# A change to a kernel

A Trainium2 kernel in raw Bass. Each change is traced through the code before it is run; then its result is given, and at the end why.

## The inputs

From the reference program:

~~~python
kernel_name = 'mk_prb_d1_jaxref_r8_756402'
_drawn_inputs = setup_inputs
def setup_inputs(seed: int=0):
    np.random.seed(seed)
    _w = jnp.asarray
    def _L0_attn_setup():
        import jax, jax.numpy as jnp
        import numpy as np
        HEADS = 16
        KV_HEADS = 8
        DIMS = 64
        IN_DIMS = 128
        B, S = (2, 256)
        def rope(x):
            seq_len, dim = (x.shape[-2], x.shape[-1])
            thetas = 1.0 / 1250 ** (jnp.arange(0, dim, 2) / dim)
            ang = jnp.arange(1, seq_len + 1)[:, None] * thetas[None, :]
            cos, sin = (jnp.cos(ang), jnp.sin(ang))
            xe, xo = (x[..., ::2], x[..., 1::2])
            real = xe * cos - xo * sin
            imag = xe * sin + xo * cos
            return jnp.stack([real, imag], axis=-1).reshape(x.shape)
        key = jax.random.key(seed)
        k1, k2, k3, k4, k5 = jax.random.split(key, 5)
        q = jax.random.normal(k1, (B, S, IN_DIMS), dtype=jnp.float32)
        sd = 1.0 / np.sqrt(IN_DIMS)
        Wq = jax.random.normal(k2, (IN_DIMS, HEADS * DIMS), dtype=jnp.float32) * sd
        Wk = jax.random.normal(k3, (IN_DIMS, KV_HEADS * DIMS), dtype=jnp.float32) * sd
        Wv = jax.random.normal(k4, (IN_DIMS, KV_HEADS * DIMS), dtype=jnp.float32) * sd
        Wo = jax.random.normal(k5, (HEADS * DIMS, IN_DIMS), dtype=jnp.float32) / np.sqrt(HEADS * DIMS)
        return {'q': q, 'Wq': Wq, 'Wk': Wk, 'Wv': Wv, 'Wo': Wo}
    _L0_attn_in = _L0_attn_setup()
    def _L0_ffn_setup():
        import jax, jax.numpy as jnp
        import numpy as np
        DIM = 128
        HIDDEN = 384
        SCALE = 1.0 / 127.0
        def _dequant(w_int, dtype):
            return w_int.astype(dtype) * jnp.asarray(SCALE, dtype)
        key = jax.random.key(seed)
        k_x, k_g, k_u, k_d = jax.random.split(key, 4)
        x = jax.random.normal(k_x, (4, 256, DIM), dtype=jnp.float32)
        w_gate = jax.random.randint(k_g, (HIDDEN, DIM), -127, 128, dtype=jnp.int32)
        w_up = jax.random.randint(k_u, (HIDDEN, DIM), -127, 128, dtype=jnp.int32)
        w_down = jax.random.randint(k_d, (DIM, HIDDEN), -127, 128, dtype=jnp.int32)
        return {'x': x, 'w_gate': w_gate, 'w_up': w_up, 'w_down': w_down}
    _L0_ffn_in = _L0_ffn_setup()
    _d = {'L0_attn_q': _L0_attn_in['q'], 'L0_attn_Wq': _L0_attn_in['Wq'], 'L0_attn_Wk': _L0_attn_in['Wk'], 'L0_attn_Wv': _L0_attn_in['Wv'], 'L0_attn_Wo': _L0_attn_in['Wo'], 'L0_ffn_w_gate': _L0_ffn_in['w_gate'], 'L0_ffn_w_up': _L0_ffn_in['w_up'], 'L0_ffn_w_down': _L0_ffn_in['w_down']}
    _x0 = _d['L0_attn_q']
    _d['L0_attn_q'] = jax.random.normal(jax.random.fold_in(jax.random.key(seed), 1), (4, 1024, 128), dtype=_x0.dtype)
    del _x0
    return _d
def setup_inputs(seed=0):
    import zlib
    import numpy as np
    out = dict(_drawn_inputs(seed))
    spreads = {}
    factors = {'L0_attn_Wq': 8.0, 'L0_attn_Wk': 8.0, 'L0_attn_Wv': 8.0, 'L0_attn_Wo': 8.0}
    for name, (base, spread) in spreads.items():
        noise = np.random.default_rng([zlib.crc32(name.encode()), seed]).standard_normal(out[name].shape)
        drawn = base * np.exp(spread * noise) if base else spread * noise
        out[name] = jnp.asarray(drawn.astype(out[name].dtype))
    for name, factor in factors.items():
        out[name] = (out[name] * factor).astype(out[name].dtype)
    return out
~~~

## The kernel

This version passes the check below. Parts that the changes do not touch are left out, as marked.

~~~python
import numpy as np
import concourse.bass as bass
from concourse import mybir
from contextlib import ExitStack
B, S, D = 4, 1024, 128
HEADS, DIMS = 16, 64
E = DIMS // 2
HG = 4
G = HEADS // HG
STEPS = B * G
UNITS = 2 * STEPS
HALF = S // 2
KT = S // 128
QT = HALF // 128
HID = 384
HT = HID // 128
NT = B * S // 128
SPLIT_K = 3 * E
SCORE_K = SPLIT_K + 2
RING = 4
EPS = 1e-5
TILES = HG * QT
PACKS = 2 * 13
UNITS_B = UNITS // B
CHUNKS = B * S // HALF
# ... lines 26 to 34 stand in the diff
    ["", "m pv", "", "m den_last m den_sum"],
    ["", "m pv", "", "m m"],
    ["", "m pv", "", "m transpose_den m"],
    ["", "m pv", "", "transpose_inv"],
    ["", "q0 pv", "", "q1 transpose_max"],
# ... lines 40 to 43 left out
EXP_OF = [n for h in range(HG) for n, heads in enumerate(EXPS) if h in heads]
# ... lines 45 to 47 left out
def build(nc, x, tables, w_qkv, wo_even, wo_odd, w_gu, w_down, ident_in, out):
# ... lines 49 to 51 left out
    NB = NW // 128
    xT_dram = nc.dram_tensor("xT_scratch", (128, 2, B * S), F32, kind="Internal").ap()
    w_dram = nc.dram_tensor("w_scratch", (128, G, 2, NW), F32, kind="Internal").ap()
    y_dram = nc.dram_tensor("y_scratch", (128, NT, D), F32, kind="Internal").ap()
    ctx = ExitStack()
    with ctx:
        def keep(name, shape, dt=F32, scope=ctx):
            return scope.enter_context(nc.sbuf_tensor(name, shape, dt))
        def sem(name):
            return ctx.enter_context(nc.semaphore(name))
        ident = keep("ident", [128, 128])
        ones = keep("ones", [128, E])
        w_stage = keep("w_stage", [128, 2, NB, 128], F32R)
        x_stage = keep("x_stage", [128, 2, S], F32R)
        table = keep("table", [128, 2, 4, HALF])
        rope = keep("rope", [128, 4, HALF])
        qk_stage = keep("qk_stage", [128, 4, 2, HALF], F32R)
        v_stage = keep("v_stage", [128, KT, 128])
        v_sb = [keep(f"v{n}", [128, KT, 128]) for n in range(2)]
        wo_sum = keep("wo_sum", [128, G, D])
        wo_stage = [keep(f"wo_stage{n}", [128, D]) for n in range(2)]
        row_max = keep("row_max", [128, TILES])
        max_hl = keep("max_hl", [128, 2, TILES])
        max_rows = keep("max_rows", [2 * TILES, 128])
        o_raw = keep("o_raw", [128, HALF])
        den = keep("den", [128, HALF])
        den_inv = keep("den_inv", [128, QT, HG])
        y_part = keep("y_part", [128, HALF])
        o_norm = keep("o_norm", [128, HALF])
        y_acc = keep("y_acc", [128, KT, D])
        wgu = keep("wgu", [128, 2, 2 * HT, 128], F32R)
        wdn = keep("wdn", [128, HT, D])
        qk_pack = [None, None]
        with ExitStack() as early:
            w_raw = keep("w_raw", [128, G, NB, 128], F32, early)
            wgu_int = keep("wgu_int", [128, 2 * HT, 128], I32, early)
            wdn_int = keep("wdn_int", [128, HT, D], I32, early)
        qk_pack[0] = keep("qk_pack0", [128, 2, 2, HG, HALF], F32R)
        with ExitStack() as early:
            w_split = keep("w_split", [128, G, 2, NB, 128], F32R, early)
            hidden = keep("hidden", [128, HT, HALF], F32, early)
            silu = keep("silu", [128, 2, HALF], F32, early)
            stats = keep("stats", [128, NT, 6], F32, early)
            mean_var = keep("mean_var", [128, NT, 2], F32, early)
            rstd = keep("rstd", [128, 4, NT], F32, early)
        qk_pack[1] = keep("qk_pack1", [128, 2, 2, HG, HALF], F32R)
        with ExitStack() as early:
            xT_hl = keep("xT_hl", [128, 2, B * S], F32R, early)
        prob = keep("prob", [128, RING, HG, HALF])
# ... lines 101 to 107 stand in the diff
        y_ffn = [o_raw, y_part, o_norm, den]
        bank_o = ctx.enter_context(nc.psum_tensor("bank_o", [128, 512], F32))
# ... lines 110 to 119 stand in the diff
        w_hi, w_lo, filled, gu_f, gu_hi, gu_lo, wo_done = (sem("w_hi"), sem("w_lo"), sem("filled"), sem("gu_f"),
                                                          sem("gu_hi"), sem("gu_lo"), sem("wo_done"))
        gate_ready, up_ready, silu_done, hid_done = sem("gate_ready"), sem("up_ready"), sem("silu_done"), sem("hid_done")
        down_ready, down_read, yf_done, rstd_done = sem("down_ready"), sem("down_read"), sem("yf_done"), sem("rstd_done")
        proj_ready, rope_read, rope_done, hi_done, lo_done, v_staged = (sem("proj_ready"), sem("rope_read"),
            sem("rope_done"), sem("hi_done"), sem("lo_done"), sem("v_staged"))
        max_ready, max_read, max_hi, max_lo, maxT_ready, maxT_read = (sem("max_ready"), sem("max_read"),
            sem("max_hi"), sem("max_lo"), sem("maxT_ready"), sem("maxT_read"))
        score_ready, prob_ready, pv_done, pair_done, sum_done, den_ready = (sem("score_ready"),
            sem("prob_ready"), sem("pv_done"), sem("pair_done"), sem("sum_done"), sem("den_ready"))
        o_read, den_read, denT_ready, inv_done, inv_spread, inv_ready = (sem("o_read"), sem("den_read"),
            sem("denT_ready"), sem("inv_done"), sem("inv_spread"), sem("inv_ready"))
        o_done, y_ready, y_read, y_added = sem("o_done"), sem("y_ready"), sem("y_read"), sem("y_added")
        block = ctx.enter_context(nc.Block())
        def at_least(eng, s, n):
            if isinstance(n, int) and n <= 0:
                return
            eng.wait_ge(s, n)
        def is_first(u):
            return isinstance(u, int) and u == 0
# ... lines 140 to 144 left out
        def is_second(u):
            return isinstance(u, int) and u <= 1
        def capped(n, most):
            return min(n, most) if isinstance(n, int) else n
        @block.sync
        def _(sp):
            sp.dma_start(x_all[:, 0:KT, :], x[0].rearrange("(n p) d -> p n d", p=128)).then_inc(x0_in, 16)
            sp.dma_start(ident[:], ident_in).then_inc(w_in, 16)
# ... lines 153 to 161 stand in the diff
                sp.dma_start(w_stage[:].bitcast(F32).rearrange("p a c m -> p a (c m)"),
                             w_dram[:, bass.ds(g, 1), :, :].rearrange("p g a n -> p (g a) n")).then_inc(wx_in, 16)
                sp.dma_start(x_stage[:].bitcast(F32), xT_dram[:, :, bass.ds(b * S, S)]).then_inc(wx_in, 16)
# ... lines 165 to 200 stand in the diff
            def store_out(b):
                sp.dma_start(out[bass.ds(b, 1)].rearrange("b (n p) d -> p (b n) d", p=128), y_acc[:]).then_inc(out_done, 16)
            def step(s, b, g, last_pair):
                n = g % 2
                if not (last_pair and n == 1):
                    at_least(sp, pv_done, 16 * s)
                if not last_pair:
# ... lines 208 to 210 left out
                    load_wx(nxt % G, b + nxt // G)
                    load_tables(nxt % G)
                if not (last_pair and n == 1):
                    sp.wait_ge(lo_done, 4 * s + 6)
                    sp.wait_ge(v_staged, 2 * s + 3)
                    pack_half(1 - n, 0)
                sp.dma_start(wo_stage[n][:], wo_sum[:, g, :]).then_inc(wo_in, 16)
                if not (last_pair and n == 1):
                    sp.wait_ge(v_staged, 2 * s + 4)
                    sp.wait_ge(lo_done, 4 * s + 8)
                    pack_half(1 - n, 1)
                pack_max(2 * s + 1, n, 1)
                if g == 0 and not (isinstance(b, int) and b == 0):
# ... lines 224 to 226 left out
                    sp.dma_start(y_acc[:], y_dram[:, bass.ds(b * KT, KT), :]).then_inc(y_in, 16)
                if not (last_pair and n == 1):
                    pack_max(2 * s + 2, 1 - n, 0)
            def batch(b, last):
                for g in range(G):
                    step(4 * b + g, b, g, last and g >= G - 2)
            batch(0, False)
            with sp.Fori(1, B - 1) as b:
                batch(b, False)
            batch(B - 1, True)
            sp.wait_ge(y_added, UNITS)
            store_out(B - 1)
            sp.wait_ge(out_done, 16 * B)
        @block.tensor
        def _(pe):
            mm = nc.tensor.matmul
            def project(c, w, t, s, w_from=w_stage, x_from=x_stage):
                cols = slice(t * HALF, (t + 1) * HALF)
                if w_from is w_stage:
                    pe.wait_ge(wx_in, 32 * (s - 1))
                at_least(pe, rope_read, 4 * w + c - 3)
                for n, (a, r) in enumerate(((0, 0), (1, 0), (0, 1))):
                    last = mm(scores[:, c, :], w_from[:, a, c, :], x_from[:, r, cols], start=n == 0, stop=n == 2)
                last.then_inc(proj_ready, 1)
            def project_v(w, t, w_from=w_stage, x_from=x_stage):
                for j in range(QT):
                    at = t * HALF + j * 128
                    for n, (a, r) in enumerate(((0, 0), (1, 0), (0, 1))):
                        last = mm(bank_m[:, j * 128:(j + 1) * 128], x_from[:, r, at:at + 128], w_from[:, a, 4, :],
                                  start=n == 0, stop=n == 2)
                last.then_inc(proj_ready, 1)
            def max_tile(v, m, n, t, places=2):
                at_least(pe, max_read, TILES * v + m + 1 - places)
                h = m // QT
                for c in range(2):
                    last = mm(scores[:, 2 * (m % places) + c, :], qk_pack[n][0:SPLIT_K, 0, t, h, (m % QT) * 128:(m % QT + 1) * 128],
                              qk_pack[n][0:SPLIT_K, 1, c, h, :], start=True, stop=True)
                last.then_inc(max_ready, 1)
            def transpose_max(v):
                pe.wait_ge(max_lo, v + 1)
                if is_first(v):
                    pe.wait_ge(hid_done, FF)
                nc.tensor.transpose(bank_m[0:2 * TILES, 0:128], max_hl[:].rearrange("p a m -> p (a m)"), ident[:]).then_inc(maxT_ready, 1)
            def pv(u, kt, n):
                pe.wait_ge(prob_ready, NE * (KT * u + kt + 1))
                if kt == 0:
                    at_least(pe, o_read, u)
                for h in range(HG):
                    last = mm(bank_o[h * E:(h + 1) * E, :], v_sb[n][:, kt, h * E:(h + 1) * E], prob[:, kt % RING, h, :],
                              start=kt == 0, stop=kt == KT - 1)
                last.then_inc(pv_done, 1)
            def denominators(u, t, z):
                if z == 0:
                    at_least(pe, y_read, u)
                    pe.wait_ge(v_staged, capped(u + 5, UNITS))
                else:
                    pe.wait_ge(sum_done, 5 * u + 5)
                part = prob_sum[:, t] if z == 1 else prob[:, (KT - 1) % RING]
                for h in range(HG):
                    last = mm(bank_m[h * E:(h + 1) * E, :], ones[:], part[:, h, :], start=z == 0, stop=z == 1)
                if z == 1:
                    last.then_inc(den_ready, 1)
            def transpose_den(u):
                pe.wait_ge(den_read, u + 1)
                for j in range(QT):
                    last = nc.tensor.transpose(bank_m[:, j * 128:(j + 1) * 128], den[:, j * 128:(j + 1) * 128], ident[:])
                last.then_inc(denT_ready, 1)
            def transpose_inv(u):
                pe.wait_ge(inv_spread, u + 1)
                for j in range(QT):
                    last = nc.tensor.transpose(bank_m[:, j * 128:(j + 1) * 128], den[:, j * 128:(j + 1) * 128], ident[:])
                last.then_inc(inv_ready, 1)
            def project_out(u, n, s):
                pe.wait_ge(o_done, u + 1)
                pe.wait_ge(wo_in, 16 * (s + 1))
                pe.wait_ge(v_staged, capped(u + 6, UNITS))
                for j in range(QT):
                    last = mm(bank_m[:, j * D:(j + 1) * D], o_norm[:, j * 128:(j + 1) * 128], wo_stage[n][:], start=True, stop=True)
# ... lines 305 to 315 stand in the diff
                    project(c, w, w % 2, w // 2, w_split[:, w // 2], xT_hl)
            def project_v_early(w):
                at_least(pe, v_staged, w)
                project_v(w, w % 2, w_split[:, w // 2], xT_hl)
            pe.wait_ge(w_in, 32)
            for n in range(2):
                transpose_x(n)
            pe.wait_ge(xT_hi, 2)
# ... lines 324 to 331 stand in the diff
            gate_bank = [bank_o, bank_s[:, 0, :]]
            up_bank = [bank_m, bank_s[:, 1, :]]
            down_bank = scores[:, 3, :]
            def down(n):
                pe.wait_ge(hid_done, n + 1)
                if n % HT == 0:
                    at_least(pe, down_read, n // HT)
                for j in range(QT):
# ... lines 340 to 346 stand in the diff
                pe.wait_ge(xT_lo, n // HT + 1)
                for k, (dst, q) in enumerate(((gate_bank[n % 2], n % HT), (up_bank[n % 2], HT + n % HT))):
                    if k == 0:
                        at_least(pe, silu_done, n - 1)
                    else:
                        at_least(pe, hid_done, n - 1)
                        pe.wait_ge(v_staged, half + 1)
                    for z, (a, r) in enumerate(((0, 0), (1, 0), (0, 1))):
# ... lines 355 to 363 stand in the diff
                if n > 0:
# ... lines 365 to 383 stand in the diff
                u, s = 4 * i + 2 * j + t, 2 * i + j
                v, w = u + 1, u + 4
                v_n, v_t = (j, 1) if t == 0 else (1 - j, 0)
                do_max = not (last_pair and j == 1 and t == 1)
                tiles = iter(range(TILES))
                def between_scores(what):
                    if what == "m" and do_max:
                        m = next(tiles)
                        if m < 2:
                            pe.wait_ge(rope_read, capped(4 * u + 14 + 2 * m, 4 * UNITS))
# ... lines 394 to 404 left out
                    elif what == "transpose_max" and do_max:
                        at_least(pe, o_done, u)
                        transpose_max(v)
                    elif what in ("q0", "q1", "q2", "q3") and not last_pair:
                        if what == "q0":
                            pe.wait_ge(max_read, TILES * (v + 1))
                        project(int(what[1]), w, t, s + 2)
                    elif what == "v" and not last_pair:
                        pe.wait_ge(maxT_read, v + 1)
                        project_v(w, t)
                pe.wait_ge(max_packed, 16 * u + 16)
# ... lines 416 to 422 stand in the diff
                        mm(bank_s[:, h % 2, :],
                           qk_pack[j][0:SCORE_K, 1, kt // QT, h, (kt % QT) * 128:(kt % QT + 1) * 128],
                           qk_pack[j][0:SCORE_K, 0, t, h, :], start=True, stop=True).then_inc(score_ready, 1)
                        for what in PLAN[kt][h].split():
# ... lines 427 to 430 left out
                            elif not is_first(u):
                                pv(u - 1, KT - 1, j if t == 1 else 1 - j)
# ... lines 433 to 437 left out
            pv(UNITS - 1, KT - 1, 1)
            project_out(UNITS - 2, 1, STEPS - 1)
            denominators(UNITS - 1, 1, 0)
            denominators(UNITS - 1, 1, 1)
            transpose_den(UNITS - 1)
            transpose_inv(UNITS - 1)
            project_out(UNITS - 1, 1, STEPS - 1)
# ... lines 445 to 457 stand in the diff
                at_least(act, max_packed, 16 * v)
                nc.scalar.copy(max_rows[:], bank_m[0:2 * TILES, 0:128]).then_inc(maxT_read, 1)
            def root(k):
                act.wait_ge(var_done, k + 1)
                A(rstd[:, 1, GROUPS[k]], rstd[:, 0, GROUPS[k]], ACT.Sqrt).then_inc(sqrt_done, 1)
            def round_w(g):
                nc.scalar.copy(w_split[:, g, 0], w_raw[:, g]).then_inc(w_hi, 1)
            def round_x(n):
                act.wait_ge(xT_ready, n + 1)
                nc.scalar.copy(xT_hl[:, 0, n * 512:(n + 1) * 512], where[n][:, :]).then_inc(xT_hi, 1)
            root(0)
            act.wait_ge(w_in, 32)
            round_w(0)
            for n in range(2):
                round_x(n)
            act.wait_ge(gu_f, 1)
# ... lines 474 to 483 stand in the diff
                if c < 2:
                    act.wait_ge(gu_lo, 1)
                    to = y_acc[:, c * QT:(c + 1) * QT, :].rearrange("p n d -> p (n d)")
                else:
                    act.wait_ge(wo_done, 1)
# ... lines 489 to 491 left out
                nc.scalar.copy(to, scores[:, 3, :]).then_inc(down_read, 1)
            for n in range(FF):
                act.wait_ge(gate_ready, n + 1)
                at_least(act, hid_done, n - 1)
                A(silu[:, n % 2, :], gate_bank[n % 2][:, :], ACT.Silu).then_inc(silu_done, 1)
# ... lines 497 to 507 stand in the diff
            read_maxT(0)
            read_down(CHUNKS - 1)
            def read_o(u):
                act.wait_ge(pv_done, 8 * u + 8)
                at_least(act, o_done, u)
                nc.scalar.copy(o_raw[:], bank_o[:]).then_inc(o_read, 1)
            def read_den(u):
                act.wait_ge(den_ready, u + 1)
                at_least(act, inv_ready, u)
                nc.scalar.copy(den[:], bank_m[:]).then_inc(den_read, 1)
            def read_y(u):
                act.wait_ge(y_ready, u + 1)
                at_least(act, y_added, u)
                nc.scalar.copy(y_part[:], bank_m[:]).then_inc(y_read, 1)
            def slot(i, j, t, last_pair):
# ... lines 523 to 525 left out
                for kt in range(KT):
# ... lines 527 to 533 left out
                    for n, heads in enumerate(EXPS):
                        h = heads[0]
                        act.wait_ge(score_ready, 32 * u + 4 * kt + heads[-1] + 1)
                        A(prob[:, kt % RING, h:heads[-1] + 1, :], bank_s[:, h % 2:heads[-1] % 2 + 1, :], ACT.Exp).then_inc(prob_ready, 1)
                        for what in AFTER_EXP.get((kt, n), "").split():
                            if what == "o" and not first:
                                read_o(u - 1)
                            if what == "v" and not first and staged:
                                stage_v(u + 3, 1 - t, s + 1 + t)
                            if what == "q" and staged:
                                round_hi(0, u + 3, 1 - t, s + 1 + t)
                            if what == "k" and staged:
                                round_hi(1, u + 3, 1 - t, s + 1 + t)
                            if what == "y" and not is_second(u):
                                read_y(u - 2)
                            if what == "den" and not first:
                                read_den(u - 1)
                            if what == "max" and not (last_pair and j == 1 and t == 1):
                                read_maxT(u + 1)
            def body(i, last_pair):
                for j in range(2):
                    for t in range(2):
                        slot(i, j, t, last_pair)
            pairs_of_steps(act, body)
            read_o(UNITS - 1)
            read_y(UNITS - 2)
            read_den(UNITS - 1)
            read_y(UNITS - 1)
        @block.vector
        def _(dve):
            V = nc.vector
            def rotate(w, t, s, pair_of=None):
                at_least(dve, lo_done, 2 * w)
                dve.wait_ge(table_in, 16 * (s + 1))
                for c in range(4):
                    if pair_of is not None and c == PAIR_AFTER:
                        pair_sum(pair_of)
                    dve.wait_ge(proj_ready, 5 * w + c + 1)
                    V.tensor_tensor(rope[:, c, :], scores[:, c, :], table[:, t, c, :], ALU.mult).then_inc(rope_read, 1)
                for k in range(2):
                    dve.wait_ge(rope_read, 4 * w + 2 * k + 2)
                    V.tensor_tensor(rope[:, 2 * k, :], rope[:, 2 * k, :], rope[:, 2 * k + 1, :], ALU.add).then_inc(rope_done, 1)
            def reduce_tile(v, m, places=2):
                dve.wait_ge(max_ready, TILES * v + m + 1)
                at = 2 * (m % places)
                V.tensor_reduce(row_max[:, m:m + 1], scores[:, at:at + 2, :].rearrange("p c k -> p (c k)"),
                                axis=AX.X, op=ALU.max).then_inc(max_read, 1)
            def split_max(v):
                dve.wait_ge(max_read, TILES * v + TILES)
                at_least(dve, maxT_ready, v)
                V.tensor_copy(max_hl[:, 0, :].bitcast(F32R), row_max[:]).then_inc(max_hi, 1)
                dve.wait_ge(max_hi, v + 1)
                V.tensor_tensor(max_hl[:, 1, :], row_max[:], max_hl[:, 0, :], ALU.subtract).then_inc(max_lo, 1)
            V.memset(ones[:], 1.0).then_inc(filled, 1)
            def statistics(k):
                tiles = GROUPS[k]
                for n in range(tiles.start, tiles.stop):
                    V.bn_stats(stats[:, n, :], x_all[:, n, :]).then_inc(stats_done, 1)
                for n in range(tiles.start, tiles.stop):
                    dve.wait_ge(stats_done, n + 1)
                    V.bn_aggr(mean_var[:, n, :], stats[:, n, :]).then_inc(aggr_done, 1)
                dve.wait_ge(aggr_done, tiles.stop)
                V.tensor_scalar(rstd[:, 0, tiles], mean_var[:, tiles, 1], EPS, None, ALU.add).then_inc(var_done, 1)
                dve.wait_ge(sqrt_done, k + 1)
                V.reciprocal(rstd[:, 2, tiles], rstd[:, 1, tiles]).then_inc(newton, 1)
                dve.wait_ge(newton, 4 * k + 1)
                V.tensor_tensor(rstd[:, 3, tiles], rstd[:, 2, tiles], rstd[:, 2, tiles], ALU.mult).then_inc(newton, 1)
                dve.wait_ge(newton, 4 * k + 2)
                V.tensor_tensor(rstd[:, 1, tiles], rstd[:, 3, tiles], rstd[:, 0, tiles], ALU.mult).then_inc(newton, 1)
                dve.wait_ge(newton, 4 * k + 3)
# ... lines 604 to 615 stand in the diff
                V.tensor_tensor(w_split[:, g, 1], w_raw[:, g], w_split[:, g, 0].bitcast(F32), ALU.subtract).then_inc(w_lo, 1)
            def low_x(n):
                dve.wait_ge(xT_hi, n + 1)
                V.tensor_tensor(xT_hl[:, 1, n * 512:(n + 1) * 512], where[n][:, :],
                                xT_hl[:, 0, n * 512:(n + 1) * 512].bitcast(F32), ALU.subtract).then_inc(xT_lo, 1)
# ... lines 621 to 626 stand in the diff
            dve.wait_ge(ffn_in, 32)
            V.tensor_scalar(wgu_f, wgu_int[:], SCALE, None, ALU.mult).then_inc(gu_f, 1)
# ... lines 629 to 637 stand in the diff
                dve.wait_ge(silu_done, n + 1)
                dve.wait_ge(up_ready, n + 1)
                at_least(dve, down_ready, n + 1 - HT)
                V.tensor_tensor(hidden[:, n % HT, :], silu[:, n % 2, :], up_bank[n % 2][:, :], ALU.mult).then_inc(hid_done, 1)
                for _ in range(TILES_AT.get(n, 0)):
                    reduce_tile(0, tile, 1)
                    tile += 1
                if n in PROJECT_AT:
                    rotate(PROJECT_AT[n], PROJECT_AT[n] % 2, PROJECT_AT[n] // 2)
# ... lines 647 to 659 stand in the diff
                dve.wait_ge(pv_done, 8 * u + 5)
                V.tensor_tensor(prob[:, 4 % RING], prob[:, 4 % RING], prob[:, 5 % RING], ALU.add).then_inc(pair_done, 1)
            def invert(u):
                dve.wait_ge(denT_ready, u + 1)
                V.reciprocal(den_inv[:], bank_m[:].rearrange("p (j h e) -> p j h e", j=QT, h=HG)[:, :, :, 0]).then_inc(inv_done, 1)
                dve.wait_ge(inv_done, u + 1)
                V.tensor_copy(den[:].rearrange("p (j h e) -> p j h e", j=QT, h=HG),
                              den_inv[:].unsqueeze(3).to_broadcast([128, QT, HG, E])).then_inc(inv_spread, 1)
            def normalise(u):
                dve.wait_ge(inv_ready, u + 1)
                dve.wait_ge(o_read, u + 1)
                at_least(dve, y_ready, u)
                V.tensor_tensor(o_norm[:], o_raw[:], bank_m[:], ALU.mult).then_inc(o_done, 1)
            def slot(i, j, t, last_pair):
                u = 4 * i + 2 * j + t
                do_max = not (last_pair and j == 1 and t == 1)
                if do_max:
                    for m in range(TILES):
# ... lines 678 to 687 left out
                if not last_pair:
                    rotate(u + 4, t, 2 * i + j + 2, u)
# ... lines 690 to 696 left out
        @block.gpsimd
        def _(pool):
            TT = nc.gpsimd.tensor_tensor
            def split_lo(w, t):
# ... lines 701 to 708 stand in the diff
            pool.wait_ge(lo_done, 4)
            nc.gpsimd.memset(qk_pack[0][SPLIT_K:SCORE_K, 1].bitcast(F32), -1.0).then_inc(filled, 1)
            pool.wait_ge(filled, 2)
            def add_x(c):
                pool.wait_ge(down_read, c + 1)
                to = y_acc[:, c * QT:(c + 1) * QT, :].rearrange("p n d -> p (n d)") if c < 2 else y_ffn[c % 4][:]
                done = TT(to, to, x_all[:, c * QT:(c + 1) * QT, :].rearrange("p n d -> p (n d)"), ALU.add)
                if c < 2:
                    done.then_inc(y_in, 8)
                else:
                    done.then_inc(yf_done, 1)
            for c in range(CHUNKS):
                if c == 4:
                    split_lo(2, 0)
# ... lines 723 to 725 left out
            pool.wait_ge(down_ready, FF)
            pool.wait_ge(yf_done, CHUNKS - 2)
            nc.gpsimd.memset(qk_pack[1][SPLIT_K:SCORE_K, 1].bitcast(F32), -1.0).then_inc(filled, 1)
            pool.wait_ge(filled, 3)
            def add_probs(u, t):
                at_least(pool, den_ready, u - 1)
                pool.wait_ge(prob_ready, NE * (KT * u + 2))
                TT(prob_sum[:, t], prob[:, 0], prob[:, 1], ALU.add).then_inc(sum_done, 1)
                for n, kt in enumerate((2, 3, 4, 6)):
                    if kt == 4:
                        pool.wait_ge(pair_done, u + 1)
                    else:
                        pool.wait_ge(prob_ready, NE * (KT * u + kt + 1))
                    pool.wait_ge(sum_done, 5 * u + n + 1)
                    TT(prob_sum[:, t], prob_sum[:, t], prob[:, kt % RING], ALU.add).then_inc(sum_done, 1)
            def add_out(u, t, b):
                pool.wait_ge(y_read, u + 1)
                pool.wait_ge(y_in, 16 * b + 16)
                at_least(pool, y_added, u)
                y = y_acc[:, t * QT:(t + 1) * QT, :].rearrange("p n d -> p (n d)")
                TT(y, y_part[:], y, ALU.add).then_inc(y_added, 1)
            def slot(i, j, t, last_pair):
                u = 4 * i + 2 * j + t
                if not (last_pair and (j, t) != (0, 0)):
                    split_lo(u + 3, 1 - t)
# ... lines 751 to 758 left out
            add_out(UNITS - 2, 0, B - 1)
            add_out(UNITS - 1, 1, B - 1)
_INPUTS = ["x", "tables", "w_qkv", "wo_even", "wo_odd", "w_gu", "w_down", "ident_in"]
def _tables():
    f = np.float32
    def angles(dim):
        e = np.arange(0, dim, 2).astype(f) / f(dim)
        theta = f(1.0) / (np.float64(1250.0) ** e.astype(np.float64)).astype(f)
        a = (np.arange(1, S + 1).astype(f)[None, :] * theta[:, None]).astype(np.float64)
        return np.cos(a).astype(f), np.sin(a).astype(f)
    qc, qs = angles(HEADS * DIMS)
    kc, ks = angles(HEADS * E)
    p = _order().reshape(G, 128)
    half = f(0.5)
    sign = np.where(p % 2 == 0, f(-1), f(1))[:, :, None]
    t = np.stack([(qc + qs)[p] * half, (qc - qs)[p] * half, kc[p // 2], ks[p // 2] * sign], axis=2)
    t = t.reshape(G, 128, 4, 2, HALF).transpose(0, 1, 3, 2, 4)
    return np.ascontiguousarray(t.astype(f))
def _order():
    return (np.arange(HEADS)[:, None] * E + np.concatenate([np.arange(0, E, 2), np.arange(1, E, 2)])[None, :]).reshape(-1)
def kernel(**inputs):
# ... lines 780 to 784 left out
    swapped = p.reshape(HEADS, 2, E // 2)[:, ::-1].reshape(-1)
    cols = [wq[:, 2 * p], wq[:, 2 * p + 1], wk[:, p], wk[:, swapped], wv]
    w_qkv = np.stack([c.reshape(D, G, 128) for c in cols], axis=2).transpose(1, 0, 2, 3).reshape(G, D, 5 * 128)
    pairs = wo.reshape(G, 128, 2, D)
    gu = np.concatenate([np.asarray(inputs["L0_ffn_w_gate"]), np.asarray(inputs["L0_ffn_w_up"])], axis=0)
    arrays = {
        "x": x,
        "tables": _tables(),
# ... lines 793 to 795 left out
        "w_gu": np.ascontiguousarray(gu.T.reshape(D, 2 * HT, 128)),
        "w_down": np.ascontiguousarray(np.asarray(inputs["L0_ffn_w_down"]).T.reshape(HT, 128, D).transpose(1, 0, 2)),
# ... lines 798 to 801 left out
    out = nc.dram_tensor("out", (B, S, D), mybir.dt.float32, kind="ExternalOutput").ap()
# ... lines 803 to 805 left out
~~~

## The check

Each version is built for the chip and then run in the instruction-level simulator with its race detector on. The run must end, and the outputs must be finite and agree with the reference within bounds. A version can fail by a data race, a semaphore race, a deadlock, NaN or inf, wrong values, a read of memory that it has not written, or a refusal by the build. The simulator fills memory that was never written with NaN and refuses most reads of bytes that still belong to an earlier tile.

## Change 1, to the kernel above

~~~diff
--- before.py
+++ after.py
@@ -26,9 +26,9 @@
 FF = CHUNKS * HT
 SCALE = float(np.float32(1.0 / 127.0))
 GROUPS = [slice(0, KT), slice(KT, NT)]
-TILES_AT = {n: 2 if n in (19, 21) else 1 for n in range(10, FF)}
-PROJECT_AT = {3: 1, 12: 2, 18: 3}
-TRANSPOSE_AT = {2: 1, 6: 2, 9: 3}
+TILES_AT = {n: 1 for n in range(6, 6 + TILES)}
+PROJECT_AT = {12: 2, 18: 3}
+TRANSPOSE_AT = {HT * c - 2: c for c in range(2, CHUNKS)}
 PLAN = [
     ["", "m pv", "", "m m"],
     ["", "m pv", "", "m project_out m"],
@@ -101,7 +101,7 @@
         with ExitStack() as early:
             x_all = keep("x_all", [128, NT, D], F32, early)
         prob_sum = keep("prob_sum", [128, 2, HG, HALF])
-        xn = [v_sb[b % 2] for b in range(B)]
+        xn = [v_sb[min(c // 2, 1)][:, c % 2 * QT:(c % 2 + 1) * QT, :] for c in range(CHUNKS)]
         wgu_f = y_acc[:, 0:2 * HT, :]
         wo_e = o_norm[:].rearrange("p (g d) -> p g d", g=G)
         wo_o = den[:].rearrange("p (g d) -> p g d", g=G)
@@ -110,10 +110,12 @@
         bank_m = ctx.enter_context(nc.psum_tensor("bank_m", [128, 512], F32))
         bank_s = ctx.enter_context(nc.psum_tensor("bank_s", [128, 2, 512], F32))
         scores = ctx.enter_context(nc.psum_tensor("scores", [128, 4, 512], F32))
-        where = [bank_o, bank_s[:, 0, :]] + 3 * [scores[:, 1, :], scores[:, 2, :]]
+        where = [bank_o, bank_s[:, 0, :]] + (CHUNKS - 2) * [scores[:, 2, :]]
         x0_in, x_in, w_in, ffn_in, wo_loaded = sem("x0_in"), sem("x_in"), sem("w_in"), sem("ffn_in"), sem("wo_loaded")
+        x0_saved = sem("x0_saved")
         w_saved, xT_saved, wx_in, table_in = sem("w_saved"), sem("xT_saved"), sem("wx_in"), sem("table_in")
         y_saved, y_in = [sem(f"y_saved{n}") for n in range(4)], sem("y_in")
+        head_packed, v_packed = [sem(f"head_packed{h}") for h in range(HG)], sem("v_packed")
         packed, max_packed, wo_in, out_done = sem("packed"), sem("max_packed"), sem("wo_in"), sem("out_done")
         stats_done, aggr_done, var_done, sqrt_done = sem("stats_done"), sem("aggr_done"), sem("var_done"), sem("sqrt_done")
         newton, xn_done, xT_ready, xT_hi, xT_lo = sem("newton"), sem("xn_done"), sem("xT_ready"), sem("xT_hi"), sem("xT_lo")
@@ -153,9 +155,9 @@
             sp.dma_start(w_raw[:].rearrange("p g c m -> p g (c m)"), w_qkv.rearrange("g p n -> p g n")).then_inc(w_in, 16)
             sp.dma_start(wgu_int[:], w_gu).then_inc(ffn_in, 16)
             sp.dma_start(wdn_int[:], w_down).then_inc(ffn_in, 16)
+            sp.dma_start(table[:], tables[0]).then_inc(table_in, 16)
             for b in range(1, B):
                 sp.dma_start(x_all[:, b * KT:(b + 1) * KT, :], x[b].rearrange("(n p) d -> p n d", p=128)).then_inc(x_in, 16)
-            sp.dma_start(table[:], tables[0]).then_inc(table_in, 16)
             sp.dma_start(wo_e, wo_even).then_inc(wo_loaded, 16)
             sp.dma_start(wo_o, wo_odd).then_inc(wo_loaded, 16)
             def load_wx(g, b):
@@ -165,36 +167,45 @@
             def load_tables(g):
                 sp.dma_start(table[:].rearrange("p t c q -> p (t c q)"),
                              tables[bass.ds(g, 1)].rearrange("g p t c q -> p (g t c q)")).then_inc(table_in, 16)
+            def pack_head(n, t, h, done):
+                for r, parts in enumerate((slice(0, 3, 2), slice(0, 4, 3), slice(1, 3))):
+                    sp.dma_start(qk_pack[n][r * E:(r + 1) * E, :, t, h, :].bitcast(F32),
+                                 qk_stage[h * E:(h + 1) * E, parts, t, :].bitcast(F32)).then_inc(done, 16)
             def pack_half(n, t):
                 for h in range(HG):
-                    for r, parts in enumerate((slice(0, 3, 2), slice(0, 4, 3), slice(1, 3))):
-                        sp.dma_start(qk_pack[n][r * E:(r + 1) * E, :, t, h, :].bitcast(F32),
-                                     qk_stage[h * E:(h + 1) * E, parts, t, :].bitcast(F32)).then_inc(packed, 16)
+                    pack_head(n, t, h, packed)
                 sp.dma_start(v_sb[n][:, t * QT:(t + 1) * QT, :], v_stage[:, t * QT:(t + 1) * QT, :]).then_inc(packed, 16)
             def pack_max(v, n, t):
                 sp.wait_ge(maxT_read, v + 1)
                 sp.dma_start(qk_pack[n][SPLIT_K:SCORE_K, 0, t].bitcast(F32).rearrange("r h q -> r (h q)"),
                              max_rows[:]).then_inc(max_packed, 16)
-            sp.wait_ge(rope_read, 8)
-            load_tables(1)
             sp.wait_ge(lo_done, 4)
-            sp.wait_ge(v_staged, 2)
-            sp.wait_ge(xT_ready, 6)
             sp.wait_ge(w_hi, G)
             sp.wait_ge(w_lo, G)
             sp.wait_ge(gu_f, 2)
-            pack_half(0, 0)
-            pack_half(0, 1)
+            for h in range(HG):
+                for t in range(2):
+                    pack_head(0, t, h, head_packed[h])
+            sp.wait_ge(rope_read, 8)
+            load_tables(1)
+            sp.wait_ge(v_staged, 2)
+            sp.wait_ge(xT_ready, 2)
+            for t in range(2):
+                sp.dma_start(v_sb[0][:, t * QT:(t + 1) * QT, :], v_stage[:, t * QT:(t + 1) * QT, :]).then_inc(v_packed, 16)
             sp.dma_start(w_dram, w_split[:].rearrange("p g a c m -> p g a (c m)").bitcast(F32)).then_inc(w_saved, 16)
-            sp.wait_ge(xT_hi, NT // 4)
-            sp.wait_ge(xT_lo, NT // 4)
-            sp.dma_start(xT_dram, xT_hl[:].bitcast(F32)).then_inc(xT_saved, 16)
+            sp.wait_ge(xT_hi, 2)
+            sp.wait_ge(xT_lo, 2)
+            sp.dma_start(xT_dram[:, :, 0:S], xT_hl[:, :, 0:S].bitcast(F32)).then_inc(x0_saved, 16)
             for c in range(2, CHUNKS):
                 if c == CHUNKS - 1:
+                    sp.wait_ge(xT_hi, NT // 4)
+                    sp.wait_ge(xT_lo, NT // 4)
+                    sp.dma_start(xT_dram[:, :, S:], xT_hl[:, :, S:].bitcast(F32)).then_inc(xT_saved, 16)
                     pack_max(0, 0, 0)
                 sp.wait_ge(yf_done, c - 1)
                 sp.dma_start(y_dram[:, c * QT:(c + 1) * QT, :].rearrange("p n d -> p (n d)"), y_ffn[c % 4][:]).then_inc(y_saved[c % 4], 16)
             sp.wait_ge(w_saved, 16)
+            sp.wait_ge(x0_saved, 16)
             sp.wait_ge(xT_saved, 16)
             for n in range(4):
                 sp.wait_ge(y_saved[n], 16 * len(range(n, CHUNKS, 4)) - (16 if n < 2 else 0))
@@ -305,11 +316,11 @@
                 last.then_inc(y_ready, 1)
             def transpose_x(n):
                 pe.wait_ge(xn_done, 4 * n + 4)
-                if n > 3:
-                    pe.wait_ge(xT_hi, n - 1)
-                    pe.wait_ge(xT_lo, n - 1)
+                if n > 2:
+                    pe.wait_ge(xT_hi, n)
+                    pe.wait_ge(xT_lo, n)
                 for k in range(4):
-                    last = nc.tensor.transpose(where[n][:, k * 128:(k + 1) * 128], xn[n // 2][:, n % 2 * 4 + k, :], ident[:])
+                    last = nc.tensor.transpose(where[n][:, k * 128:(k + 1) * 128], xn[n][:, k, :], ident[:])
                 last.then_inc(xT_ready, 1)
             def project_early(w):
                 for c in range(4):
@@ -324,8 +335,9 @@
             pe.wait_ge(xT_lo, 2)
             pe.wait_ge(w_hi, 1)
             pe.wait_ge(w_lo, 1)
-            project_early(0)
-            project_v_early(0)
+            for w in range(2):
+                project_early(w)
+                project_v_early(w)
             pe.wait_ge(gu_lo, 1)
             pe.wait_ge(gu_hi, 1)
             pe.wait_ge(gu_f, 2)
@@ -340,7 +352,7 @@
                     last = mm(down_bank[:, j * D:(j + 1) * D], hidden[:, n % HT, j * 128:(j + 1) * 128], wdn[:, n % HT, :],
                               start=n % HT == 0 and j == 0, stop=n % HT == HT - 1 and j == QT - 1)
                 last.then_inc(down_ready, 1)
-            tile, half = 0, 0
+            tile, half = 0, 1
             for n in range(FF):
                 cols = slice(n // HT * HALF, (n // HT + 1) * HALF)
                 pe.wait_ge(xT_hi, n // HT + 1)
@@ -355,9 +367,7 @@
                         last = mm(dst[:, :], wgu[:, a, q, :], xT_hl[:, r, cols], start=z == 0, stop=z == 2)
                     last.then_inc(gate_ready if k == 0 else up_ready, 1)
                 for _ in range(TILES_AT.get(n, 0)):
-                    if tile == 0:
-                        pe.wait_ge(packed, 16 * PACKS)
-                        pe.wait_ge(xT_lo, NT // 4)
+                    pe.wait_ge(head_packed[tile // QT], 96)
                     pe.wait_ge(rope_read, 4 * half + 2)
                     max_tile(0, tile, 0, 0, 1)
                     tile += 1
@@ -365,19 +375,21 @@
                     pe.wait_ge(rope_read, 4 * half + 4)
                     down(n - 1)
                 if n in TRANSPOSE_AT:
-                    for k in range(2):
-                        transpose_x(2 * TRANSPOSE_AT[n] + k)
+                    pe.wait_ge(rope_read, 4 * half + 3)
+                    transpose_x(TRANSPOSE_AT[n])
                 if n in PROJECT_AT:
                     half = PROJECT_AT[n]
                     at_least(pe, max_read, tile)
                     pe.wait_ge(down_read, n // HT)
-                    pe.wait_ge(xT_lo, 4 if half == 1 else NT // 4)
-                    pe.wait_ge(w_lo, half // 2 + 1)
+                    pe.wait_ge(xT_hi, sum(at <= n for at in TRANSPOSE_AT) + 2)
+                    pe.wait_ge(xT_lo, sum(at <= n for at in TRANSPOSE_AT) + 2)
+                    pe.wait_ge(w_lo, 2)
                     project_early(half)
                     pe.wait_ge(hid_done, n + 1)
                     project_v_early(half)
             transpose_max(0)
             down(FF - 1)
+            pe.wait_ge(v_packed, 32)
             pe.wait_ge(down_read, CHUNKS)
             pe.wait_ge(filled, 2)
             def slot(i, j, t, last_pair):
@@ -416,7 +428,7 @@
                 if isinstance(u, int) and u == 2:
                     pe.wait_ge(filled, 3)
                 if do_max and t == 1:
-                    pe.wait_ge(packed, 16 * PACKS * (s + 2))
+                    pe.wait_ge(packed, 16 * PACKS * (s + 1))
                 for kt in range(KT):
                     for h in range(HG):
                         at_least(pe, prob_ready, NE * (KT * u + kt) + (EXP_OF[h - 2] + 1 if h > 1 else EXP_OF[h + 2] + 1 - NE))
@@ -445,13 +457,20 @@
         @block.scalar
         def _(act):
             A = nc.scalar.activation
+            def stage_free(s):
+                if isinstance(s, int) and s == 1:
+                    for h in range(HG):
+                        act.wait_ge(head_packed[h], 96)
+                    act.wait_ge(v_packed, 32)
+                else:
+                    at_least(act, packed, 16 * PACKS * (s - 1))
             def round_hi(c, w, t, s):
                 act.wait_ge(rope_done, 2 * w + c + 1)
-                at_least(act, packed, 16 * PACKS * s)
+                stage_free(s)
                 nc.scalar.copy(qk_stage[:, 2 * c, t, :], rope[:, 2 * c, :]).then_inc(hi_done, 1)
             def stage_v(w, t, s):
                 act.wait_ge(proj_ready, 5 * w + 5)
-                at_least(act, packed, 16 * PACKS * s)
+                stage_free(s)
                 nc.scalar.copy(v_stage[:, t * QT:(t + 1) * QT, :].rearrange("p n d -> p (n d)"), bank_m[:]).then_inc(v_staged, 1)
             def read_maxT(v):
                 act.wait_ge(maxT_ready, v + 1)
@@ -474,10 +493,12 @@
             nc.scalar.copy(wgu[:, 0], wgu_f).then_inc(gu_hi, 1)
             for g in range(1, G):
                 round_w(g)
-            root(1)
-            stage_v(0, 0, 0)
-            for c in range(2):
-                round_hi(c, 0, 0, 0)
+            for w in range(2):
+                stage_v(w, w, 0)
+                for c in range(2):
+                    round_hi(c, w, w, 0)
+                if w == 0:
+                    root(1)
             gate_bank = [bank_o, bank_s[:, 0, :]]
             def read_down(c):
                 act.wait_ge(down_ready, HT * (c + 1))
@@ -497,11 +518,10 @@
                 if n > 0 and n % HT == 0:
                     read_down(n // HT - 1)
                 if n in TRANSPOSE_AT:
-                    for k in range(2):
-                        round_x(2 * TRANSPOSE_AT[n] + k)
+                    round_x(TRANSPOSE_AT[n])
                 if n in PROJECT_AT:
                     stage_v(PROJECT_AT[n], PROJECT_AT[n] % 2, PROJECT_AT[n] // 2)
-                if 0 < PROJECT_AT.get(n - 2, 0) < 3:
+                if PROJECT_AT.get(n - 2) == 2:
                     w = PROJECT_AT[n - 2]
                     for c in range(2):
                         round_hi(c, w, w % 2, w // 2)
@@ -604,12 +624,13 @@
                 V.tensor_scalar(rstd[:, 3, tiles], rstd[:, 1, tiles], -0.5, 1.5, ALU.mult, ALU.add).then_inc(newton, 1)
                 dve.wait_ge(newton, 4 * k + 4)
                 V.tensor_tensor(rstd[:, 1, tiles], rstd[:, 2, tiles], rstd[:, 3, tiles], ALU.mult).then_inc(rstd_done, 1)
-            def normalise_x(b):
-                dve.wait_ge(rstd_done, min(b, 1) + 1)
-                at_least(dve, xT_ready, 2 * b - 2)
-                for n in range(KT):
-                    at = b * KT + n
-                    V.tensor_scalar(xn[b][:, n, :], x_all[:, at, :], mean_var[:, at, 0:1], rstd[:, 1, at:at + 1],
+            def normalise_x(c):
+                dve.wait_ge(rstd_done, min(c // 2, 1) + 1)
+                if c >= 4:
+                    dve.wait_ge(xT_ready, c - 1)
+                for k in range(QT):
+                    at = c * QT + k
+                    V.tensor_scalar(xn[c][:, k, :], x_all[:, at, :], mean_var[:, at, 0:1], rstd[:, 1, at:at + 1],
                                     ALU.subtract, ALU.mult).then_inc(xn_done, 1)
             def low_w(g):
                 dve.wait_ge(w_hi, g + 1)
@@ -621,6 +642,7 @@
             dve.wait_ge(x0_in, 16)
             statistics(0)
             normalise_x(0)
+            normalise_x(1)
             low_w(0)
             for n in range(2):
                 low_x(n)
@@ -629,9 +651,10 @@
             V.tensor_scalar(wdn[:], wdn_int[:], SCALE, None, ALU.mult).then_inc(gu_f, 1)
             dve.wait_ge(gu_hi, 1)
             V.tensor_tensor(wgu[:, 1], wgu_f, wgu[:, 0].bitcast(F32), ALU.subtract).then_inc(gu_lo, 1)
+            rotate(0, 0, 0)
             dve.wait_ge(x_in, 16 * (B - 1))
             statistics(1)
-            rotate(0, 0, 0)
+            rotate(1, 1, 0)
             up_bank = [bank_m, bank_s[:, 1, :]]
             tile = 0
             for n in range(FF):
@@ -647,13 +670,7 @@
                 if n + 1 in TRANSPOSE_AT:
                     normalise_x(TRANSPOSE_AT[n + 1])
                 if n in TRANSPOSE_AT:
-                    for k in range(2):
-                        low_x(2 * TRANSPOSE_AT[n] + k)
-                if n < G - 1:
-                    low_w(n + 1)
-                if n == 5:
-                    dve.wait_ge(wo_loaded, 32)
-                    V.tensor_tensor(wo_sum[:], wo_e, wo_o, ALU.add).then_inc(wo_done, 1)
+                    low_x(TRANSPOSE_AT[n])
             split_max(0)
             def pair_sum(u):
                 dve.wait_ge(prob_ready, NE * (KT * u + 6))
@@ -701,8 +718,14 @@
                 for k in range(2):
                     pool.wait_ge(hi_done, 2 * w + k + 1)
                     TT(qk_stage[:, 2 * k + 1, t, :], rope[:, 2 * k, :], qk_stage[:, 2 * k, t, :].bitcast(F32), ALU.subtract).then_inc(lo_done, 1)
-            for w in range(2):
-                split_lo(w, w % 2)
+            for g in range(1, G):
+                pool.wait_ge(w_hi, g + 1)
+                pool.wait_ge(w_lo, g)
+                TT(w_split[:, g, 1], w_raw[:, g], w_split[:, g, 0].bitcast(F32), ALU.subtract).then_inc(w_lo, 1)
+            split_lo(0, 0)
+            pool.wait_ge(wo_loaded, 32)
+            TT(wo_sum[:], wo_e, wo_o, ALU.add).then_inc(wo_done, 1)
+            split_lo(1, 1)
             pool.wait_ge(w_hi, G)
             pool.wait_ge(w_lo, G)
             pool.wait_ge(gu_f, 2)
~~~

### Trace

1. The diff, in order.
 - `TILES_AT` becomes one tile at n=6..21; `PROJECT_AT` loses 3:1; `TRANSPOSE_AT` becomes {4:2, 7:3, 10:4, 13:5, 16:6, 19:7}.
 - `xn` is per chunk, in v_sb[0] for c=0,1 and v_sb[1] afterwards. `where[2:]` is `scores[:,2]`.
 - New semaphores are `x0_saved`, `head_packed[0..3]` and `v_packed`.
 - Sync: the table load is earlier, step 0's pack is split by head, and the xT save is cut in two.
 - PE: both early projections run before the FFN, one transpose runs per stop, waits change, and `packed` thresholds drop by one step.
 - ACT: `stage_free`, w=0 and w=1 staged first, `root(1)` between them.
 - DVE: per-chunk `normalise_x`, `rotate(1)` before the loop. Low weights 1..3 and `wo_sum` move to Pool.

2. Does the front deadlock? DVE runs `rotate(0)`, then `statistics(1)`, which needs `root(1)`. ACT reaches `root(1)` after `stage_v(0)` and `round_hi(·,0)`, which need proj_ready 5 and rope_done 2, both already possible. PE's `project(c,1)` waits rope_read 1..4 from `rotate(0)`, and its V part waits v_staged 1. `rotate(1)` waits lo_done 2. Pool's `split_lo(0)` follows w_hi 2..4 (ACT has issued `round_w` by then) and w_lo 1 from DVE. Pool's wait for wo_loaded 32 meets unconditional DMAs. Every arrow points backwards, so the front moves.

3. Is `w_lo` a semaphore race with two incrementers? DVE makes the value 1. Pool waits `w_lo, g` before each g, giving 2, 3, 4 in order. PE's wait for 2 therefore means g=1 finished, and w_hi 2 precedes it. The operands are SBUF and legal for GpSimd. Closed.

4. Scores banks.
 - At n=4, transpose 2 waits rope_read 7, so bank 2 of w=1 has been read. Transpose c>2 waits xT_hi and xT_lo of c.
 - At n=12 the transposes with at<=12 number 3, so xT_hi and xT_lo 5 cover chunks 0..4, bank 2's last reader. Max tiles 0..6 have been read through max_read 7, and bank 3 through down_read 4.
 - At n=18 the figures are 7 chunks, 13 tiles and down_read 6.
 - At n=19, transpose 7 waits rope_read 15.
 - Max tiles wait rope_read 4*half+2 for banks 0 and 1, and down waits 4*half+4 for bank 3.

 No two engines meet in a bank.

5. bank_m: up n=0 waits v_staged 2. `project_v_early(2)` follows hid_done 13, and up n=14 waits v_staged 3. The same holds at n=18 and n=20. This closes.

6. Are xn slots overwritten too soon? c=4 reuses c=2's place after xT_ready 3; c=7 waits xT_ready 6, covering c=5. The V pack into v_sb[0] follows xT_ready 2. Packs into v_sb[1] come after sync's xT_hi 8. Gate n=6 needs chunk 2, transposed at n=4 and lowered by DVE at n=4. Gate n=21 needs chunk 7, transposed at n=19. Closed.

7. Pack counts: a head has 2 halves times 3 DMAs times 16 = 96, as waited. `stage_free(1)` waits all four heads and v_packed 32, so stage writes for w=2,3 follow the reads. For s=2 the threshold is 416, step 1's 26 DMAs. PE at u=1 waits 416 as well. qk_pack[0] lies over w_raw and the integer weights; sync has waited w_hi, w_lo 4 and gu_f 2.

8. Tables and wo: `load_tables(1)` follows rope_read 8, both halves having been used. ACT waits wo_done before writing y_ffn over `o_norm` and `den`. Sync's later read of wo_sum follows yf_done, behind that wait. Good.

9. The xT save. `xT_hl` is 2*4096*4 = 32 KiB per partition in an early scope, and `prob` (4 slots of 8 KiB) takes that place next. Formerly one DMA with `xT_saved` read all of it. Now `xT_hl[:, :, 0:S]` signals `x0_saved` and the rest `xT_saved`. The first covers bytes 0..4 KiB and 16..20 KiB, that is, the first half (heads 0 and 1) of prob slots 0 and 2. Who holds the first Exp into `prob[:, 0]` until that DMA has finished reading?

10. The chain to that Exp is score_ready, PE's max_packed 16, and `pack_max(0,0,0)`. Sync issues that pack at c=7, before `sp.wait_ge(x0_saved, 16)`, so nothing is relayed from it. The packs for u=1 do follow the wait, but slot 0's Exps do not need them. Before slot 0, PE's printed waits are v_packed, down_read and filled: v_packed was issued before the save, and the others do not depend on it.

11. The printed lines show no ACT or PE wait on `xT_saved` either, although the passing version needed such an order. It probably sits in left-out lines 527 to 533 of ACT's slot. Those lines are unchanged and cannot name `x0_saved`, a name that this diff creates. If the wait there is on `xT_saved`, it names only the second DMA's count. A wait on something that sync issues later, such as wx_in, would cover both.

12. Does the shared queue supply the order? The Trainium skill's DMA page says that, within one queue of one SDMA engine, a later completion means an earlier descriptor has finished reading, so on silicon two 128-partition transfers on one queue would probably be safe. It also names the completion semaphore as the order a kernel author has. The kernel itself keeps four `y_saved` semaphores for same-queue stores, which suggests that queue order alone is not credited. Under such a detector, the Exp into slots 0 and 2 and the x0 read are unordered.

13. Weighing: banks, counts, slots and the front all close. The open place is the read of `xT_hl[:, :, 0:S]` against Exp's writes into `prob` at u=0, since `x0_saved` is awaited only on sync and after the pack that releases the scores. The forecast is a data race there. The doubt that remains is the left-out ACT wait, and whether queue order counts.

Verdict before the run: it fails with a data race (chance of passing: 39 in 100).

### Result

The version failed with a data race.

~~~text
RaceCondition: Single-core race (core 0)
WRITE(prob) without proper synchronization with prior op READ(xT_hl) that updates xT_saved to 16, but this WRITE only waited on xT_saved >= 0. The prior op is SDMA packets on HWDGE queue of SP (qSPDynamicHW) engines 0,1,2,3,4,5,6,7,8,9,10,11,12,13,14,15 (#45 on engine 0).
Prior Instruction I-113 :  SP DMACopy wait:S[xT_lo]>=8 out=[dt.float32@xT_scratch_set+1024:[[4096, 256], [1, 1], [1, 3072]]] in=[dt.float32@xT_hl_set+1024:[[8192, 128], [4096, 2], [1, 3072]]] queue=qSPDynamicHW mode=Copy oob_is_err=True cce_op=AluOpType.bypass single_packet=False ant_dge_precooked=False  update:S[xT_saved]+=16
Current Instruction I-4550 : ACT Activation wait:S[score_ready]>=3 out=[dt.float32@prob_set+1024:[[8192, 128], [1, 512]]] in=[dt.float32@bank_s_set:[[1024, 128], [1, 512]], 0, 1, 0] func=ActivationFunctionType.Exp  update:S[prob_ready]++1
~~~

## Trying a fix

The message puts the Exp write into `prob` beside the second save, not the `x0_saved` read that step 13 suspected. In I-113 the offset 1024 and length 3072 are `xT_hl[:, :, S:]`; in I-4550 `prob_set+1024` is head 2 of slot 0, the same bytes. ACT has waited only for `xT_saved >= 0`. Before the change, the whole save stood ahead of all y stores. ACT likely waits for stores 2 and 3 through `y_saved` in the left-out lines of `read_down`, so their ring order covered that read, and still covers the first save. The second save now follows store 6. Only `pack_max(0, 0, 0)` comes between it and the first scores, and that small DMA likely does not use all 16 rings. ACT needs the save's own count before its first Exp.

~~~diff
--- before.py
+++ after.py
@@ -528,4 +528,5 @@
             read_maxT(0)
             read_down(CHUNKS - 1)
+            act.wait_ge(xT_saved, 16)
             def read_o(u):
                 act.wait_ge(pv_done, 8 * u + 8)
~~~

Every Exp follows the new wait, so the full 16 of `xT_saved` puts the whole second read before any write to `prob`. It also follows the first save on the same rings. No cycle arises: the save needs `xT_hi` 8, `xT_lo` 8 and `yf_done` 5, the last behind `read_down(6)`, all earlier in ACT's order. The remaining risk is a later race that this one hid, chiefly in left-out lines; the printed counts close. Chance of passing: 85 in 100.

The patched version passed the check.

The pass confirms that ACT's missing wait was the fault and that 16 of `xT_saved` suffices; it was not run on a chip. The patch cures the fault and keeps the split save. The same wait on PE, beside `pe.wait_ge(filled, 2)`, would also serve. The "likely" clause on `read_down` rests on left-out lines. The one on the rings of `pack_max` follows from its shape: its destination covers two partitions, so it runs on at most two engines. Neither was tested alone.

## Why change 1 failed

The DMA page of the Trainium skill gives the rule: nothing orders DMAs across the 16 engines, and of the values of a DMA's semaphore only the full count shows that the DMA has completed. Within one ring, a later packet's write does come after an earlier packet's read, so a later DMA vouches for an earlier read only on the rings that both use. Before the change, the sixteen-engine `y_dram` stores came behind the whole save, and the waits for them before `y_ffn` is reused likely carried the order; those lines are left out. A chip could store Exp results in `xT_scratch`; not run.

The trace in hindsight. The forecast was right, but the DMA it blamed was wrong: step 13's "read of `xT_hl[:, :, 0:S]`" should be the `S:` read. Step 9 found that `prob` reuses the bytes of `xT_hl`, which decides the case, but it asked only about the first save.

Step 11's "It probably sits in left-out lines 527 to 533" was a guess and false: ACT had no wait on `xT_saved`.

Step 12's "queue order alone is not credited" was also a guess and false: the order within a ring, of a later write after an earlier read, counts. So its conclusion that the Exp and the x0 read are unordered does not follow. The patched version passes with no ACT or PE wait on `x0_saved`, because the second save, on the same rings, covers the first.

Step 10's "the others do not depend on it" rests on left-out lines of `read_down`; `down_read` likely carries the `y_saved` waits.

To carry over. When a DMA that reads a buffer about to be reused is split or issued later, check which later completion used to vouch for it, and on how many engines, for each new part separately. A completion on two engines does not cover a transfer spread over sixteen.
